# A change to a kernel

A Trainium2 kernel in raw Bass. Each change is traced through the code before it is run; then its result is given, and at the end why.

## The inputs

From the reference program:

~~~python
kernel_name = 'mk_seq_preln_d2_jaxref_r4_8d7461'
~~~

The reference program's inputs, by name, type and shape:

~~~text
L0_attn_X: float32 [8, 512, 256]
L0_attn_w_G: float32 [8, 4, 256]
L0_attn_b_G: float32 [8, 4]
L0_attn_w_K: float32 [8, 64, 256]
L0_attn_w_V: float32 [8, 64, 256]
L0_attn_w_Q: float32 [8, 64, 256]
L0_attn_w_O: float32 [512, 256]
L0_attn_init_K_rec: float32 [4, 32, 64]
L0_attn_init_V_rec: float32 [4, 32, 64]
L0_ffn_ln1_weight: float32 [256]
L0_ffn_ln1_bias: float32 [256]
L0_ffn_ln2_weight: float32 [256]
L0_ffn_ln2_bias: float32 [256]
L0_ffn_qkv_weight: float32 [384, 256]
L0_ffn_proj_weight: float32 [256, 256]
L0_ffn_router_weight: float32 [256, 8]
L0_ffn_moe_w1: float32 [8, 256, 512]
L0_ffn_moe_w2: float32 [8, 512, 256]
L1_attn_WQ: float32 [16, 16, 256]
L1_attn_WK: float32 [16, 16, 256]
L1_attn_WV: float32 [16, 16, 256]
L1_attn_WO: float32 [256, 256]
L1_attn_gamma: float32 [256]
L1_attn_beta: float32 [256]
L1_ffn_w_gate: int32 [768, 256]
L1_ffn_w_up: int32 [768, 256]
L1_ffn_w_down: int32 [256, 768]
~~~

## The kernel

This version passes the check below. Parts that the changes do not touch are left out, as marked.

~~~python
from contextlib import ExitStack
import numpy as np
import concourse.bass as bass
from concourse import mybir
F32 = mybir.dt.float32
BF16 = mybir.dt.bfloat16
F16 = mybir.dt.float16
I32 = mybir.dt.int32
U32 = mybir.dt.uint32
ALU = mybir.AluOpType
ACT = mybir.ActivationFunctionType
AX = mybir.AxisListType
P = 128
NB, T, D = 8, 512, 256
NT = NB * T // P
TS = T // P
KC = D // P
# ... lines 18 to 24 left out
QKVW = NKV * (QG + 2) * HD
# ... lines 26 to 35 left out
    def __init__(self, eng, sem, base=0):
        self.eng, self.sem, self.base, self.n = eng, sem, base, 0
    def step(self, ins):
        self.n += 1
        ins.then_inc(self.sem, 1)
        self.eng.wait_ge(self.sem, self.base + self.n)
# ... lines 42 to 47 left out
def pass_gate(k, eng):
    eng.sem_inc(k.gates_passed, 1)
# ... lines 50 to 53 left out
    def sb(self, ctx, name, shape, dt=F32):
        return ctx.enter_context(self.nc.sbuf_tensor(name, shape, dt))
    def ps(self, ctx, name, shape, dt=F32):
        return ctx.enter_context(self.nc.psum_tensor(name, shape, dt))
    def sem(self, ctx, name):
        s = ctx.enter_context(self.nc.semaphore(name))
        if ctx is self.stage:
            self.stage_sems.append(s)
        return s
# ... lines 63 to 67 left out
def build(nc, a, out):
    k = Kernel(nc, a, out)
    with ExitStack() as ctx:
# ... lines 71 to 74 left out
        k.ident = k.sb(ctx, "ident", [P, P])
# ... lines 76 to 93 left out
        with ExitStack() as c2:
            k.HS = k.sb(c2, "HS", [P, NT, D])
# ... lines 96 to 150 left out
def setup(k, following):
    nc, a = k.nc, k.a
    with ExitStack() as ctx:
# ... lines 154 to 159 left out
        def _(sp):
            load_x(k, sp, 0)
            sp.dma_start(k.ident[:, :], a["ident"]).then_inc(const, 16)
# ... lines 163 to 190 left out
def recurrence(k, w, following):
# ... lines 192 to 196 left out
    with ExitStack() as ctx:
# ... lines 198 to 206 left out
        AT = k.sb(ctx, "AT", [P, 2, E0, P])
# ... lines 208 to 264 left out
            def step(i, s, has):
                if has(1):
                    stored(Tile(i, s, 1))
                if has(0):
                    deal(Tile(i, s, 0))
# ... lines 270 to 280 left out
        def _(pool):
# ... lines 282 to 297 left out
            def opened_at(c):
                pool.wait_ge(at_evac, c.t + 1 + 1)
                pool.wait_ge(scan_done, c.t + 1)
                nc.gpsimd.tensor_tensor(seed[:, c.x, :, :], firsts(AT[:, c.x, :, :]), ikv[:, :, c.u * NG:(c.u + 1) * NG],
# ... lines 302 to 304 left out
                nc.gpsimd.tensor_tensor(firsts(AT[:, c.x, :, :]), none, none, ALU.mult).then_inc(opened, 1)
            def step(i, s, has):
                if has(-1):
                    spread(Tile(i, s, -1))
                if has(0):
                    opened_at(Tile(i, s, 0))
                if isinstance(i, int) and i * TS + s in roots_at:
                    for n in roots_at[i * TS + s]:
                        roots(n)
# ... lines 314 to 316 left out
        def _(pe):
            pe.sem_inc(c_ready, 2)
            for _ in range(10):
                pe.matmul(psA[:, 0, :], k.ident[:, :], k.ident[:, :], start=True, stop=True)
            def turned(c):
                pe.wait_ge(xn_ready, c.t + 1)
                pe.wait_ge(t_evac, c.t)
                for h in range(KC):
                    mm = pe.transpose(psT[:, h, :], XN[:, c.x, h * P:(h + 1) * P], k.ident[:, :])
# ... lines 326 to 345 left out
            def decays_turned(c):
                pe.wait_ge(a_made, c.t + 1)
                pe.wait_ge(at_evac, c.t + 1)
                for e in range(E0):
                    mm = pe.transpose(psA[:, e, :], bc(A[:, c.x, e:e + 1], [P, P]), k.ident[:, :])
                mm.then_inc(a_ready, 1)
            def step(i, s, has):
                if has(0):
                    keys_values(Tile(i, s, 0))
                if has(1):
                    turned(Tile(i, s, 1))
                if has(-2):
                    sums(Tile(i, s, -2))
                if has(0):
                    decays_turned(Tile(i, s, 0))
            stream(pe, step)
        @block.scalar
        def _(act):
            act.sem_inc(kv_evac, NP)
            act.sem_inc(at_evac, 1)
            def kept(c, n):
# ... lines 367 to 370 left out
                nc.scalar.copy(KV[:, c.x, h0:h1, 0:P],
                               psKV[n][:, 0:(h1 - h0) * P].rearrange("p (h d) -> p h d", d=P)).then_inc(kv_evac, 1)
            def turned(c):
                act.wait_ge(t_ready, c.t + 1)
                act.wait_ge(xt_stored[c.u], c.i * 16 + 16)
                nc.scalar.copy(XT[:, c.u, :, :], psT).then_inc(t_evac, 1)
# ... lines 377 to 379 left out
            def decays(c):
                act.wait_ge(a_ready, c.t + 1)
                act.wait_ge(scan_done, c.t + 1)
                nc.scalar.activation(AT[:, c.x, :, :], psA[:, :, :], ACT.Relu).then_inc(at_evac, 1)
            def step(i, s, has):
                if has(0):
                    exponential(Tile(i, s, 0))
                    for n in range(NP):
                        kept(Tile(i, s, 0), n)
                if has(1):
                    turned(Tile(i, s, 1))
                if has(0):
                    decays(Tile(i, s, 0))
            stream(act, step)
        @block.vector
        def _(dve):
# ... lines 396 to 433 left out
            def scan(c):
# ... lines 435 to 439 left out
                for e in range(E0):
                    out = k.Rec[:, bass.ds(c.i, 1), L0 + c.u * P:L0 + (c.u + 1) * P, e].rearrange("p a t -> p (a t)")
                    scan = nc.vector.tensor_tensor_scan(out, AT[:, c.x, e, :], psC[c.x][:, e, :], 0.0, ALU.mult, ALU.add)
                scan.then_inc(scan_done, 1)
            def step(i, s, has):
                if has(0):
                    gate_sums(Tile(i, s, 0))
                if has(2):
                    if not isinstance(i, int) and s == TS - 2:
                        dve.wait_ge(x_root, len(groups))
                    normed(Tile(i, s, 2))
                if has(0):
                    gates(Tile(i, s, 0))
                if has(-2):
                    scan(Tile(i, s, -2))
                t = i * TS + s if isinstance(i, int) else None
                if t == -1:
                    measured(groups[1])
                    statistics(1)
                if t in (0, 1, 2):
                    measured(range(2 * TS * (t + 1), 2 * TS * (t + 2)))
                if t == TS - 1:
                    statistics(2)
            stream(dve, step)
def window_attention(k, w):
# ... lines 465 to 478 left out
    with ExitStack() as ctx:
# ... lines 480 to 535 left out
        def _(pool):
# ... lines 537 to 546 left out
            def fetch_next(t):
                pool.wait_ge(b_ready, t * MADE + (LAST_V + 1 - MADE))
                pool.wait_ge(masked, t)
                pass_gate(k, pool)
                fetch(t)
            def cover_next(t):
                pool.wait_ge(r_ready, t + 1)
                pass_gate(k, pool)
# ... lines 555 to 560 left out
            def step(j, s, late):
                if b1 := lagging(j, s, late, 1):
                    normed(b1)
                if late < 0 or not isinstance(j, int) or j < NB // 2 - 1:
                    b = At(j, s, 0)
                    if late >= 0 and b.q == NQ - 3:
                        fetch_next(b.t + 2)
                    if late >= 0 and b.q == NQ - 1:
                        pool.wait_ge(n_done, b.g)
                        cover_next(b.t + 2)
# ... lines 571 to 579 left out
        def _(pe):
# ... lines 581 to 585 left out
            def make(t, n, bank=psB, banks=1):
# ... lines 587 to 594 left out
                else:
                    pe.wait_ge(r_ready, t + 1)
                    for q in range(4 * part, min(4 * part + 4, NQ + 1)):
                        mm = pe.transpose(bank[:, q % 4 * P:(q % 4 + 1) * P],
                                          R[:, q * QB:(q + 1) * QB, :].rearrange("d t e -> d (t e)"), k.ident[:, :])
                mm.then_inc(b_ready, 1)
            def scores(b):
# ... lines 602 to 605 left out
                pass_gate(k, pe)
# ... lines 607 to 612 left out
            def transposes(b):
# ... lines 614 to 616 left out
                for n in range(2 * KEYS // P):
                    mm = pe.transpose(psP[b.q % 2][:, n, :], both[:, n * P:(n + 1) * P], k.ident[:, :])
# ... lines 619 to 636 left out
            def step(j, s, late):
                if late >= 0:
                    b = At(j, s, 0)
                    scores(b)
                if b2 := lagging(j, s, late, 2):
                    transposes(b2)
                if b3 := lagging(j, s, late, 3):
                    values(b3)
                b4 = lagging(j, s, late, 4)
                if b4 and b4.q % 4 == 3:
                    project(b4, 0)
                b5 = lagging(j, s, late, 5)
                if b5 and b5.q % 4 == 3:
                    project(b5, 1)
                if late >= 0 and b.q in made_at and b.following:
                    make(b.t + 1, order.index(made_at[b.q]))
# ... lines 653 to 656 left out
        def _(act):
# ... lines 658 to 660 left out
            def made(t, r, n, bank=psB):
                what, part = order[n]
                act.wait_ge(b_ready, t * MADE + n + 1)
                if what == "Q":
                    pair, half = part // 2, part % 2
                    for x in range(2):
                        ins = nc.scalar.copy(QT[r][0:DK, half * NQ:(half + 1) * NQ, 2 * pair + x, :],
                                             bank[x * DK:(x + 1) * DK, 0:T // 2].rearrange("d (b t) -> d b t", b=NQ))
                else:
                    w = min(4, NQ + 1 - 4 * part)
                    ins = nc.scalar.copy(V[r][:, 4 * part:4 * part + w, :],
# ... lines 672 to 680 left out
            def turned(b):
                act.wait_ge(o_ready, b.g + 1 + 2)
                act.wait_ge(z_ready, b.t * TS + b.q // 4 + 1)
                nc.scalar.copy(YT[:, :, b.q * QB:(b.q + 1) * QB],
                               psO[b.q % 2][:, 0:P].rearrange("p (h t) -> p h t", h=4)).then_inc(y_evac, 1)
            def step(j, s, late):
                if late >= 0:
                    b = At(j, s, 0)
                    exponentials(b)
                if b3 := lagging(j, s, late, 3):
                    turned(b3)
                if late >= 0 and b.q in made_at and b.following:
                    made(b.t + 1, 1 - b.r, order.index(made_at[b.q]))
# ... lines 694 to 697 left out
        def _(dve):
# ... lines 699 to 724 left out
            def add(b):
# ... lines 726 to 730 left out
                pass_gate(k, dve)
                nc.vector.bn_stats(k.BST[:, bass.ds(n, 1), :].rearrange("p a c -> p (a c)"), x).then_inc(z_added, 1)
            def step(j, s, late):
                if b1 := lagging(j, s, late, 1):
                    inverted(b1)
                if late >= 0:
                    maxima(At(j, s, 0))
                if b2 := lagging(j, s, late, 2):
                    turned(b2)
                b6 = lagging(j, s, late, 6)
                if b6 and b6.q % 4 == 3:
                    add(b6)
            turns(dve, step, 6)
def position_attention(k):
    nc, a = k.nc, k.a
    S = NB
    G = 4
    def units(rows):
        return [(s, t, min(t + G, s + 1)) for s in rows for t in range(0, s + 1, G)]
    own_rows_s, own_rows_v = (S - 1,), (S - 1,)
    score_units = units([s for s in range(S) if s not in own_rows_s])
    value_units = units([s for s in range(S) if s not in own_rows_v])
    own_scores, own_values = units(own_rows_s), units(own_rows_v)
    NU = len(score_units)
    NO = len(own_values)
    assert NU == len(value_units) == 10 and NO == len(own_scores) == 2
    parts = ((0, S // 2, S // 2), (S // 2, S, S))
    NI = TS * S
    EARLY, FIRST = 16, 20
    with ExitStack() as ctx:
        k.open_stage(ctx)
        wqkv = k.sb(ctx, "wqkv", [P, KC, QKVW])
        lnqw, lnqb = k.sb(ctx, "ln1w", [P, KC]), k.sb(ctx, "ln1b", [P, KC])
        xmean, xvar, xtmp = k.sb(ctx, "x_mean", [P, NT]), k.sb(ctx, "x_var", [P, NT]), k.sb(ctx, "x_tmp", [P, NT])
        roots = k.sb(ctx, "x_roots", [P, 2, NT])
        shifts = k.sb(ctx, "x_shifts", [P, 2, NT])
        XQ = k.sb(ctx, "q_XN", [P, 4, D])
        XQT = k.sb(ctx, "q_XT", [P, 2, KC, P])
        wp = k.sb(ctx, "wp", [P, KC, D])
        wr = k.sb(ctx, "wr", [P, KC, NE])
        lnw, lnb = k.sb(ctx, "rl_w", [P, KC]), k.sb(ctx, "rl_b", [P, KC])
        sc = k.sb(ctx, "sc", [P, S, S, NH])
        PRs = k.sb(ctx, "a_PR", [P, 2, S, S, NH])
        mx = k.sb(ctx, "a_mx", [P, S, NH])
        prodS = k.sb(ctx, "prodS", [P, 3, G, D])
        prodV = k.sb(ctx, "prodV", [P, 3, G, D])
        ownS = k.sb(ctx, "ownS", [P, G, D])
        ownV = k.sb(ctx, "ownV", [P, NO, G, D])
        AT = k.sb(ctx, "o_AT", [P, 2, KC, P])
        mean, var = k.sb(ctx, "o_mean", [P, S]), k.sb(ctx, "o_var", [P, S])
        tmp, rstd = k.sb(ctx, "o_tmp", [P, S]), k.sb(ctx, "o_rstd", [P, S])
        shift = k.sb(ctx, "o_shift", [P, S])
        scaled = k.sem(ctx, "a_scaled")
        spare = k.sb(ctx, "o_spare", [P, 1])
        XN = k.sb(ctx, "o_XN", [P, 4, D])
        XT = k.sb(ctx, "o_XT", [P, 2, KC, P])
        psA = [k.ps(ctx, f"o_psA{s}", [P, KC, P]) for s in range(2)]
        psH = [k.ps(ctx, f"o_psH{s}", [P, QKVW]) for s in range(2)]
        psQ = k.ps(ctx, "q_psQ", [P, QKVW])
        psT = [k.ps(ctx, f"o_psT{s}", [P, KC, P]) for s in range(2)]
        psL = k.ps(ctx, "o_psL", [P, S, NE])
        weights, steps = k.sem(ctx, "a_weights"), k.sem(ctx, "a_steps")
        s_made, s_summed = k.sem(ctx, "a_s_made"), k.sem(ctx, "a_s_summed")
        sub_ready, exp_ready, p_ready = k.sem(ctx, "a_sub"), k.sem(ctx, "a_exp"), k.sem(ctx, "a_p")
        v_made, v_used = k.sem(ctx, "a_v_made"), k.sem(ctx, "a_v_used")
        own_made, own_used = k.sem(ctx, "a_own_made"), k.sem(ctx, "a_own_used")
        a_evac = k.sem(ctx, "a_a_evac")
        h_ready, h_added = k.sem(ctx, "a_h_ready"), k.sem(ctx, "a_h_added")
        var_ready, root = k.sem(ctx, "a_var_ready"), k.sem(ctx, "a_root")
        xn_ready, t_ready, t_evac = k.sem(ctx, "a_xn_ready"), k.sem(ctx, "a_t_ready"), k.sem(ctx, "a_t_evac")
        l_ready, l_copied = k.sem(ctx, "a_l_ready"), k.sem(ctx, "a_l_copied")
        best_found = k.sem(ctx, "a_best_found")
        q_weights, x_steps, x_var_ready = k.sem(ctx, "q_weights"), k.sem(ctx, "x_steps"), k.sem(ctx, "x_var_ready")
        x_root, x_scaled = k.sem(ctx, "x_root"), k.sem(ctx, "x_scaled")
# ... lines 805 to 810 stand in the diff
        def turns(eng, turn):
            turn(0, True, False, False)
            turn(1, True, True, False)
            for i in range(2, TS):
                turn(i, True, True, True)
            turn(TS, False, True, True)
            turn(TS + 1, False, False, True)
        def token_tile(m):
            return m // S + m % S * TS
        def q_bank(m):
            return (psQ, psH[0], psH[1])[m % 3] if m < EARLY else psQ
        def micro_steps(i, s):
            if i == 0:
                return range(FIRST) if s == 0 else ()
            if i == 1:
                return range(FIRST + 2 * s, min(FIRST + 2 * s + 2, NI + 2))
            return ()
        def row(s, bt):
            return k.QKV[:, bass.ds(bt + s * TS, 1), :].rearrange("p a (g c) -> p (a g) c", g=NKV)
        def fwd(x):
            return x.rearrange("p (g j d) -> p g j d", g=NKV, j=QG)
        def score_product(eng, dst, bt, s, t):
            q = row(s, bt)[:, :, 0:QG * HD].rearrange("p g (j d) -> p g j d", j=QG)
            kk = row(t, bt)[:, :, QG * HD:QG * HD + HD].unsqueeze(2)
            return eng.tensor_tensor(fwd(dst), q, bc(kk, [P, NKV, QG, HD]), ALU.mult)
        def value_product(eng, dst, bt, s, t):
            v = row(t, bt)[:, :, QG * HD + HD:].unsqueeze(2)
            p = PRs[:, bt % 2, s, t, :].rearrange("p (g j) -> p g j", g=NKV).unsqueeze(3)
            return eng.tensor_tensor(fwd(dst), bc(p, [P, NKV, QG, HD]), bc(v, [P, NKV, QG, HD]), ALU.mult)
        @block.sync
        def _(sp):
            sp.dma_start(wqkv[:, :, :], a["qkv1"].rearrange("(k p) n -> p k n", p=P)).then_inc(q_weights, 16)
            sp.dma_start(lnqw[:, :], a["ln1w"]).then_inc(q_weights, 16)
            sp.dma_start(lnqb[:, :], a["ln1b"]).then_inc(q_weights, 16)
            sp.dma_start(wp[:, :, :], a["proj"].rearrange("(k p) n -> p k n", p=P)).then_inc(weights, 16)
            sp.dma_start(wr[:, :, :], a["router"].rearrange("(k p) n -> p k n", p=P)).then_inc(weights, 16)
            sp.dma_start(lnw[:, :], a["ln2w"]).then_inc(weights, 16)
            sp.dma_start(lnb[:, :], a["ln2b"]).then_inc(weights, 16)
            for x in range(4):
                sp.sem_inc(row_stored[x], 16)
            with sp.Fori(0, TS) as j:
                for s in range(S):
                    sp.wait_ge(xn_ready, j * S + s + 1)
                    sp.dma_start(k.rows_dram[bass.ds(j * P + s * T, P), :], XN[:, s % 4, :]).then_inc(row_stored[s % 4], 16)
            for x in range(4):
                sp.wait_ge(row_stored[x], 16 + 16 * TS * S // 4)
        @block.gpsimd
        def _(pool):
            k.clear_finished()
            def turn(i, entering, leaving, last):
                for m in range(NU + 1):
                    if entering and m < NU:
                        s, t0, t1 = score_units[m]
                        pool.wait_ge(q_copied, i * S + s + 1)
                        pool.wait_ge(s_summed, i * NU + m + 1)
                        pass_gate(k, pool)
                        for t in range(t0, t1):
                            ins = score_product(nc.gpsimd, prodS[:, (i * NU + m) % 3, t - t0, :], i, s, t)
                        ins.then_inc(s_made, 1)
                    n = m - 1
                    if leaving and n >= 0:
                        s, t0, t1 = value_units[n]
                        pool.wait_ge(p_ready, (i - 1) * 2 + (1 if s < S // 2 else 2))
                        pool.wait_ge(v_used, i * NU - NU + n + 1)
                        pass_gate(k, pool)
                        for t in range(t0, t1):
                            ins = value_product(nc.gpsimd, prodV[:, ((i - 1) * NU + n) % 3, t - t0, :], i - 1, s, t)
                        ins.then_inc(v_made, 1)
            turns(pool, turn)
        @block.tensor
        def _(pe):
            pe.sem_inc(v_used, 3)
            pe.sem_inc(own_used, NO)
            for _ in range(14):
                pe.matmul(psA[0][:, 0, :], k.ident[:, :], k.ident[:, :], start=True, stop=True)
            pe.wait_ge(q_weights, 48)
            def turned_in(m):
                if m < EARLY:
                    pe.wait_ge(xq_by_dve, m + 1)
                else:
                    pe.wait_ge(xq_by_act, m - EARLY + 1)
                if m >= 2:
                    pe.wait_ge(qt_evac, (m - 1) * KC)
                for c in range(KC):
                    mm = pe.transpose(psT[m % 2][:, c, :], XQ[:, m % 4, c * P:(c + 1) * P], k.ident[:, :])
                mm.then_inc(qt_ready, 1)
            def projected_in(m):
                pe.wait_ge(qt_evac, (m + 1) * KC)
                if m >= EARLY:
                    pe.wait_ge(q_copied, m)
                elif m >= 3:
                    pe.wait_ge(q_copied, m - 2)
                for c in range(KC):
                    mm = pe.matmul(q_bank(m)[:, :], XQT[:, m % 2, c, :], wqkv[:, c, :], start=(c == 0), stop=(c == KC - 1))
                mm.then_inc(q_ready, 1)
            def attended(j, s):
                pe.wait_ge(a_evac, j * S + s + 1)
                own = s in own_rows_v
                us = own_values if own else value_units
                for n, (s_, t0, t1) in enumerate(us):
                    if s_ != s:
                        continue
                    pe.wait_ge(own_made if own else v_made, j * len(us) + n + 1)
                    src = ownV[:, n, :, :] if own else prodV[:, (j * NU + n) % 3, :, :]
                    w = t1 - t0
                    if j == TS - 1 and not own:
                        pe.wait_ge(v_folded, n + 1)
                        w = (w + 1) // 2
                    for t in range(w):
                        for c in range(KC):
                            mm = pe.matmul(psA[s % 2][:, c, :], src[:, t, c * P:(c + 1) * P], k.ident[:, :],
                                           start=(t0 + t == 0 and c == 0), stop=(t1 == s + 1 and t == w - 1 and c == KC - 1),
                                           skip_group_check=True)
# ... lines 924 to 932 stand in the diff
                pe.wait_ge(t_evac, (j * S + s) * KC + KC)
                for c in range(KC):
                    mm = pe.transpose(psT[s % 2][:, c, :], XN[:, s % 4, c * P:(c + 1) * P], k.ident[:, :])
                mm.then_inc(t_ready, 1)
            def logits(j, s):
                pe.wait_ge(t_evac, (j * S + s) * KC + KC + 2 * KC)
                if s == 0:
                    pe.wait_ge(l_copied, j + 1)
                for c in range(KC):
                    mm = pe.matmul(psL[:, s, :], XT[:, s % 2, c, :], wr[:, c, :],
                                   start=(s == 0 and c == 0), stop=(s == S - 1 and c == KC - 1), skip_group_check=True)
                mm.then_inc(l_ready, 1)
            def turn(i, entering, leaving, last):
                if i == 1:
                    pe.wait_ge(weights, 64)
                    pe.wait_ge(q_copied, EARLY)
                for s in range(S + 4):
                    for m in micro_steps(i, s):
                        if m < NI:
                            turned_in(m)
                        if 1 <= m <= NI:
                            projected_in(m - 1)
                    if leaving and s < S:
                        attended(i - 1, s)
                    if leaving and 1 <= s <= S:
                        project(i - 1, s - 1)
                    if last and 3 <= s < S + 3:
                        turned(i - 2, s - 3)
                    if last and s >= 4:
                        logits(i - 2, s - 4)
            turns(pe, turn)
        @block.scalar
        def _(act):
# ... lines 966 to 971 stand in the diff
            act.wait_ge(q_weights, 48)
            def normed_in(m):
                t = token_tile(m)
                act.wait_ge(x_scaled, 2)
                act.wait_ge(qt_ready, m - 3)
                nc.scalar.activation(XQ[:, m % 4, :], k.X[:, t, :], ACT.Identity, bias=shifts[:, 1, t:t + 1],
                                     scale=roots[:, 1, t:t + 1]).then_inc(xq_by_act, 1)
            def turned_in(m):
                act.wait_ge(qt_ready, m + 1)
                if m >= 2:
                    act.wait_ge(q_ready, m - 1)
                for c in range(KC):
                    nc.scalar.activation(XQT[:, m % 2, c, :], psT[m % 2][:, c, :], ACT.Identity, bias=lnqb[:, c:c + 1],
                                         scale=lnqw[:, c:c + 1]).then_inc(qt_evac, 1)
            def copied(m):
                act.wait_ge(q_ready, m + 1)
                nc.scalar.copy(k.QKV[:, token_tile(m), :], q_bank(m)[:, :]).then_inc(q_copied, 1)
            def exponential(i, part):
                s0, s1, t1 = parts[part]
                act.wait_ge(sub_ready, i * 2 + part + 1)
                x = PRs[:, i % 2, s0:s1, 0:t1, :].rearrange("p s t h -> p s (t h)")
                nc.scalar.activation(x, x, ACT.Exp, scale=0.25).then_inc(exp_ready, 1)
            def residual(j, s):
                t = j + s * TS
# ... lines 996 to 1001 stand in the diff
                act.wait_ge(row_stored[s % 4], j * 32 + (s // 4 * 16 + 16))
                hs = k.HS[:, bass.ds(j + s * TS, 1), :].rearrange("p a c -> p (a c)")
                nc.scalar.activation(XN[:, s % 4, :], hs, ACT.Identity, bias=shift[:, s:s + 1],
                                     scale=rstd[:, s:s + 1]).then_inc(xn_ready, 1)
            def turn(i, entering, leaving, last):
                if i == 1:
                    act.wait_ge(weights, 64)
                if last:
                    act.wait_ge(var_ready, i - 1)
                    nc.scalar.activation(var[:, :], var[:, :], ACT.Sqrt).then_inc(root, 1)
                for s in range(S + 3):
                    if last and s < S:
                        normed(i - 2, s)
                    if entering and i and s == 3:
                        exponential(i, 0)
                    for m in micro_steps(i, s):
                        if i == 0 and m == 13:
                            exponential(i, 0)
                        if EARLY <= m < NI:
                            normed_in(m)
                        if 1 <= m <= NI:
                            turned_in(m - 1)
                        if m >= 2:
                            copied(m - 2)
                    if leaving and s < S:
                        residual(i - 1, s)
                    if entering and s == S - 2:
                        exponential(i, 1)
                    if leaving and s < S:
                        j, own = i - 1, s in own_rows_v
                        n = sum(s_ <= s for s_, _, _ in (own_values if own else value_units))
# ... lines 1033 to 1038 stand in the diff
                        act.wait_ge(l_ready, j * S + s2 + 1)
                        for c in range(KC):
                            nc.scalar.activation(XT[:, s2 % 2, c, :], psT[s2 % 2][:, c, :], ACT.Identity,
                                                 bias=lnb[:, c:c + 1], scale=lnw[:, c:c + 1]).then_inc(t_evac, 1)
                if last:
                    act.wait_ge(l_ready, j * S + S + 2)
                    nc.scalar.copy(k.LG[:, :, bass.ds(j, 1), :].rearrange("p s a e -> p s (a e)"),
                                   psL[:, :, :]).then_inc(l_copied, 1)
            turns(act, turn)
# ... lines 1048 to 1054 stand in the diff
            def by_t(x, part):
                s0, s1, t1 = parts[part]
                return x[:, s0:s1, 0:t1, :].rearrange("p s t h -> p s h t")
            def each(part):
                s0, s1, t1 = parts[part]
                return mx[:, s0:s1, :], [P, s1 - s0, NH, t1]
            def summed(src, s, t0, t1):
                return nc.vector.tensor_reduce(sc[:, s, t0:t1, :], src[:, 0:t1 - t0, :].rearrange(
                    "p t (h d) -> p t h d", d=HD), AX.X, ALU.add)
            def own_score(i, n, ch):
                s, t0, t1 = own_scores[n]
                dve.wait_ge(q_copied, i * S + S)
                for t in range(t0, t1):
                    m = ch.mark(score_product(nc.vector, ownS[:, t - t0, :], i, s, t))
                ch.after(m)
                ch.step(summed(ownS, s, t0, t1))
            def own_value(j, n):
                s, t0, t1 = own_values[n]
                dve.wait_ge(own_used, j * NO + n + 1)
                pass_gate(k, dve)
                for t in range(t0, t1):
                    ins = value_product(nc.vector, ownV[:, n, t - t0, :], j, s, t)
                ins.then_inc(own_made, 1)
            def folded(j, n):
                s, t0, t1 = value_units[n]
                w, kept = t1 - t0, (t1 - t0 + 1) // 2
                x = prodV[:, (j * NU + n) % 3, :, :]
                dve.wait_ge(v_made, j * NU + n + 1)
                if w == 1:
                    dve.sem_inc(v_folded, 1)
                else:
                    nc.vector.tensor_tensor(x[:, 0:w - kept, :], x[:, 0:w - kept, :], x[:, kept:w, :],
                                            ALU.add).then_inc(v_folded, 1)
            def probabilities(j, part, ch):
                PR = PRs[:, j % 2, :, :, :]
                row, shape = each(part)
                dve.wait_ge(exp_ready, j * 2 + part + 1)
                ch.step(nc.vector.tensor_reduce(row, by_t(PR, part), AX.X, ALU.add))
                ch.step(nc.vector.reciprocal(row, row))
                nc.vector.tensor_tensor(by_t(PR, part), by_t(PR, part), bc(row.unsqueeze(3), shape),
                                        ALU.mult).then_inc(p_ready, 1)
                dve.wait_ge(p_ready, j * 2 + part + 1)
            def maxima(i, part, ch):
                PR = PRs[:, i % 2, :, :, :]
                row, shape = each(part)
                dve.wait_ge(s_summed, i * NU + (4 if part == 0 else NU) + 3)
                ch.step(nc.vector.tensor_reduce(row, by_t(sc, part), AX.X, ALU.max))
                if i >= 2:
                    dve.wait_ge(v_made, (i - 1) * NU)
                    dve.wait_ge(own_made, (i - 1) * NO)
                nc.vector.tensor_tensor(by_t(PR, part), by_t(sc, part), bc(row.unsqueeze(3), shape),
# ... lines 1106 to 1119 stand in the diff
                dve.wait_ge(root, j + 1)
                dve.wait_ge(xn_ready, j * S) if not (isinstance(j, int) and j == 0) else None
                ch.step(nc.vector.reciprocal(rstd[:, :], var[:, :]))
                nc.vector.scalar_tensor_tensor(shift[:, :], mean[:, :], -1.0, rstd[:, :], ALU.mult, ALU.mult).then_inc(scaled, 1)
            def chosen(n):
                if n == 0:
                    dve.wait_ge(l_copied, TS - 1 + 1)
                for m in range(n * (TS - 1), (n + 1) * (TS - 1)):
                    t = m // (TS - 1) * TS + m % (TS - 1)
                    nc.vector.max(k.best[:, t, :], k.LG[:, t // TS, t % TS, :]).then_inc(best_found, 1)
                dve.wait_ge(best_found, (n + 1) * (TS - 1))
# ... lines 1131 to 1137 stand in the diff
            def turn(i, entering, leaving, last):
                before = ENTER * min(i, TS) + LEAVE * max(i - 1, 0) if isinstance(i, int) else i * (ENTER + LEAVE) - LEAVE
                before = before + (i - 2) * LAST if last else before
                ch = Chain(dve, steps, before + 1)
                for n in range(NU):
                    if entering:
                        s, t0, t1 = score_units[n]
                        dve.wait_ge(s_made, i * NU + n + 1)
                        summed(prodS[:, (i * NU + n) % 3, :, :], s, t0, t1).then_inc(s_summed, 1)
                        if i == 0 and n < EARLY - S:
                            normed_in(S + n)
                        own_at = own_score_at if i else own_score_first
                        if n in own_at:
                            own_score(i, own_at[n], ch)
                    if leaving and n == 0:
                        probabilities(i - 1, 1, ch)
                    if last and n == 0:
                        for s in (S - 4, S - 3):
                            add(i - 2, s, ch)
                    if last and n == 1:
                        for s in (S - 2, S - 1):
                            add(i - 2, s, ch)
                    if last and n == 2:
                        statistics(i - 2, ch)
                    if entering and n == 3:
                        maxima(i, 0, ch)
                    if entering and n == 7:
                        probabilities(i, 0, ch)
                    if leaving and n in own_value_at:
                        own_value(i - 1, own_value_at[n])
                    if last and not leaving and n >= 2:
                        chosen(n - 2)
                    if leaving and not entering:
                        folded(i - 1, n)
                    if leaving and n in add_at:
                        add(i - 1, add_at[n], ch)
                if entering:
                    maxima(i, 1, ch)
                assert ch.n == ENTER * entering + LEAVE * leaving + LAST * last, ch.n
            def normed_in(m):
                t = token_tile(m)
                if m >= 4:
                    dve.wait_ge(qt_ready, m - 3)
                nc.vector.tensor_scalar(XQ[:, m % 4, :], k.X[:, t, :], xmean[:, t:t + 1], roots[:, 1, t:t + 1],
                                        ALU.subtract, ALU.mult).then_inc(xq_by_dve, 1)
            def double_norm():
                ch = Chain(dve, x_steps)
                me, mo, ve, vo = k.BST[:, :, 1], k.BST[:, :, 4], k.BST[:, :, 2], k.BST[:, :, 5]
                m1 = ch.mark(nc.vector.tensor_tensor(xtmp[:, :], me, mo, ALU.subtract))
                m2 = ch.mark(nc.vector.tensor_tensor(xvar[:, :], ve, vo, ALU.add))
                m3 = ch.mark(nc.vector.tensor_tensor(xmean[:, :], me, mo, ALU.add))
                ch.after(m1)
                m4 = ch.mark(nc.vector.tensor_tensor(xtmp[:, :], xtmp[:, :], xtmp[:, :], ALU.mult))
                ch.after(m3)
                ch.mark(nc.vector.tensor_scalar(xmean[:, :], xmean[:, :], 0.5, None, ALU.mult))
                ch.after(m4)
                ch.step(nc.vector.scalar_tensor_tensor(xvar[:, :], xtmp[:, :], D / 4.0, xvar[:, :], ALU.mult, ALU.add))
                nc.vector.tensor_scalar(roots[:, 1, :], xvar[:, :], (1.0 + EPS) / D, EPS * EPS, ALU.mult,
                                        ALU.add).then_inc(x_var_ready, 1)
# ... lines 1197 to 1209 left out
def route(k, following, next_w):
# ... lines 1211 to 1214 left out
    with ExitStack() as ctx:
        k.open_stage(ctx)
        before = k.sb(ctx, "before", [P, P])
# ... lines 1218 to 1250 left out
        def warm(pe, times):
            for n in range(times):
                pe.matmul(psW[:, :], before[:, :], k.ident[:, :], start=True, stop=True)
# ... lines 1254 to 1386 left out
def experts(k, weights):
    nc, a = k.nc, k.a
    CH = 2 * P
    NCH = CAP // CH
    with ExitStack() as ctx:
# ... lines 1392 to 1399 left out
        psH = [[k.ps(ctx, f"e_psH{s}{h}", [P, 2, CH]) for h in range(2)] for s in range(2)]
# ... lines 1401 to 1405 left out
        h_ready, h_done = k.sem(ctx, "e_h_ready"), k.sem(ctx, "e_h_done")
# ... lines 1407 to 1428 left out
        def _(pool):
            assert NE == NB
            for g in range(NE * NCH):
# ... lines 1432 to 1437 left out
                if g % NCH == NCH - 1:
                    i = g // NCH
                    x = k.X[:, i * TS:(i + 1) * TS, :]
                    nc.gpsimd.tensor_tensor(x, x, k.HS[:, i * TS:(i + 1) * TS, :], ALU.add)
        @block.tensor
        def _(pe):
            pe.sem_inc(y_ready, N)
            pe.sem_inc(x_ready, 2)
            for n in range(24):
                pe.matmul(psX[:, 0, 0:P], k.ident[:, :], k.ident[:, :], start=True, stop=True)
            def turn(i, c):
                pe.wait_ge(x_loaded[c % 2], i * (32 * N // 2) + 32 * (c // 2 + 1))
                pe.wait_ge(x_evac, (i * N + c) * 2 + 2)
                for j in range(2):
                    for kc in range(KC):
                        mm = pe.transpose(psX[:, kc, j * P:(j + 1) * P], XE[:, c % 2, j, kc * P:(kc + 1) * P], k.ident[:, :])
                mm.then_inc(x_ready, 1)
            def hidden(i, c):
# ... lines 1456 to 1459 left out
                for half in range(2):
                    pe.wait_ge(h_done, (i * N + c) * 2 + half + 1)
                    for m in range(2):
                        for kc in range(KC):
                            f = (half * 2 + m) * P
                            mm = pe.matmul(psH[c % 2][half][:, m, :], w1[:, s, kc, f:f + P], XT[:, c % 2, kc, :],
                                           start=(m == 0 and kc == 0), stop=(m == 1 and kc == KC - 1), skip_group_check=True)
                    mm.then_inc(h_ready, 1)
# ... lines 1468 to 1485 left out
        def _(act):
# ... lines 1487 to 1493 left out
            for g in range(ALL):
                act.wait_ge(y_ready, g + 1 + N - 2)
                for half in range(2):
                    act.wait_ge(h_ready, g * 2 + half + 1)
                    nc.scalar.activation(HT[:, g % 2, 2 * half:2 * half + 2, :], psH[g % 2][half][:, :, :],
# ... lines 1499 to 1559 left out
def retention_swiglu(k, w):
# ... lines 1561 to 1563 left out
    with ExitStack() as ctx:
# ... lines 1565 to 1632 left out
        FIRST, LAST = -3, NT + 4
        def stream(eng, step):
# ... lines 1635 to 1641 left out
            for g in range(NT - TS, LAST):
# ... lines 1643 to 1660 left out
        def _(pe):
            pe.wait_ge(weights, 16 * 10)
            for n in range(44):
                pe.matmul(psK[:, 0, 0, :], causal[:, :], k.ident[:, :], start=True, stop=True)
# ... lines 1665 to 1676 left out
            def turn(x, f):
                if x:
                    pe.wait_ge(xn_ready, x.g + 1)
                    for h in range(KC):
                        mm = pe.transpose(psK[:, 0, h, :], XN[:, x.x, h * P:(h + 1) * P], k.ident[:, :])
                if f:
                    pe.wait_ge(fn_ready, f.g + 1)
                    for h in range(KC):
                        mm = pe.transpose(psK[:, 1, h, :], FN[:, f.x, h * P:(h + 1) * P], k.ident[:, :])
# ... lines 1686 to 1693 left out
            def inverses_turned(c):
                pe.wait_ge(inv_spread, c.g + 1)
                pe.wait_ge(st_done, c.g + 3)
                for h in range(KC):
                    heads = spread[:, h * (P // DH):(h + 1) * (P // DH), :].rearrange("p h d -> p (h d)")
                    mm = pe.transpose(psInv[:, h, :], heads, k.ident[:, :])
# ... lines 1700 to 1743 left out
            def turn_qk(c):
                pe.wait_ge(rot_ready, c.g + 2)
                for h in range(KC):
                    pe.transpose(psK[:, 0, h, :], Kr[:, c.s, h * P:(h + 1) * P], k.ident[:, :])
                for h in range(KC):
                    mm = pe.transpose(psK[:, 1, h, :], Qr[:, h * P:(h + 1) * P], k.ident[:, :])
# ... lines 1750 to 1770 left out
            def step(i, s, has):
                new, one, two, three = Chunk(i, s, 0), Chunk(i, s, -1), Chunk(i, s, -2), Chunk(i, s, -3)
                if has(-1):
                    scores(one, has(-4))
                if has(1) or has(-3):
                    if has(0) and not has(-1):
                        pe.wait_ge(tr_evac, turned_by(new.g - 1))
                    turn(Chunk(i, s, 1) if has(1) else None, three if has(-3) else None)
                if has(0):
                    project_qk(new, has(-4))
                if has(-2):
                    inverses_turned(two)
                if has(-3):
                    gate_up(three, 0, one if has(-1) else None)
                if has(-1):
                    from_state(one, two if has(-2) else None)
                    from_chunk(one)
                if has(-2):
                    out(two, has(-3))
                if has(-1) and not one.ends:
                    to_state(one)
                if has(0):
                    pe.wait_ge(tr_evac, turned_by(new.g)) if has(1) or has(-3) else None
                    turn_qk(new)
                if has(-3):
                    gate_up(three, 1, one if has(-1) else None)
                if has(-1):
                    variances(one, new if has(0) else None)
                if has(0):
                    project_v(new, two if has(-2) else None)
                if has(-3):
                    down(three, one if has(-1) else None)
            stream(pe, step)
        @block.scalar
        def _(act):
            nc.scalar.activation(SG[:, 1, 0:1], k.ident[:, 0:1], ACT.Silu).then_inc(sg_done, 2)
# ... lines 1807 to 1809 left out
            def turned(g, x, f):
                act.wait_ge(tr_ready, turned_by(g))
                if x:
                    ins = nc.scalar.copy(XT[:, x.x, :, :], psK[:, 0, :, :])
                if f:
                    ins = nc.scalar.copy(FT[:, :, :], psK[:, 1, :, :])
# ... lines 1816 to 1825 left out
            def result_read(c):
                act.wait_ge(r_ready, c.g + 1)
                nc.scalar.copy(R[:, c.x, :, :], psR).then_inc(r_read, 1)
            def keys_turned(c):
# ... lines 1830 to 1833 left out
                nc.scalar.copy(QT[:, c.x, :, :], psK[:, 1, :, :]).then_inc(x_evac, 1)
            def values(c):
                act.wait_ge(v_ready, c.g + 1)
                nc.scalar.copy(V[:, c.x, :], psV).then_inc(v_evac, 1)
                act.wait_ge(v_evac, c.g + 1)
                for par in range(2):
                    def side(x):
                        return x.rearrange("p (g h d) -> p g h d", h=2, d=DH)[:, :, par, :]
                    ins = nc.scalar.copy(side(Vpar[par][:, c.x, :]), side(V[:, c.x, :]))
                ins.then_inc(vpar_ready, 1)
            def inverse_spread(c):
                act.wait_ge(inverse_done, c.g + 1)
                nc.scalar.copy(spread[:, :, :], bc(inv[:, :].unsqueeze(2), [P, H1, DH])).then_inc(inv_spread, 1)
            def step(i, s, has):
                new, one, two, three = Chunk(i, s, 0), Chunk(i, s, -1), Chunk(i, s, -2), Chunk(i, s, -3)
                if has(1) or has(-3):
                    turned(new.g, Chunk(i, s, 1) if has(1) else None, three if has(-3) else None)
                if has(-2):
                    scaled(two)
                if has(-3):
                    gates(three, 0)
                if has(-1):
                    result_read(one)
                if has(0):
                    keys_turned(new)
                if has(-3):
                    gates(three, 1)
                if has(0):
                    values(new)
                if has(-1):
                    inverse_spread(one)
            stream(act, step)
        @block.gpsimd
        def _(pool):
# ... lines 1868 to 1871 left out
            def gathered(c):
# ... lines 1873 to 1881 left out
                pass_gate(k, pool)
# ... lines 1883 to 1905 left out
            def step(i, s, has):
                if has(3):
                    gathered(Chunk(i, s, 3))
                if isinstance(i, int) and i * TS + s == -2:
                    nc.gpsimd.memset(mhalves[:, :], -0.5).then_inc(stat_set, 1)
                    pool.wait_ge(stat_set, 2)
                if has(0):
                    rotated(Chunk(i, s, 0))
                if has(-1):
                    squared(Chunk(i, s, -1))
                if has(2) or has(-2):
                    row_roots(i * TS + s)
                if isinstance(i, int) and i * TS + s == -2:
                    rest_of_opening()
                if has(-1):
                    group_roots(Chunk(i, s, -1))
            stream(pool, step)
        @block.vector
        def _(dve):
# ... lines 1925 to 1976 left out
            def measured(c, which, counted):
                nc.vector.bn_stats(bst[:, which, :], row(k.X, c.g)).then_inc(bst_done, 1)
                dve.wait_ge(bst_done, counted)
                pass_gate(k, dve)
                return nc.vector.bn_aggr(stat[:, which, :], bst[:, which:which + 1, :])
            def added(c):
# ... lines 1983 to 1985 left out
                pass_gate(k, dve)
# ... lines 1987 to 2010 left out
            def step(i, s, has):
                new, one, two, three = Chunk(i, s, 0), Chunk(i, s, -1), Chunk(i, s, -2), Chunk(i, s, -3)
                next_two = Chunk(i, s, 2)
                measures, _ = counted(i, s, has)
                g = i * TS + s
                if has(-4):
                    down_added(Chunk(i, s, -4))
                if has(-1):
                    for r in range(4):
                        mask(one, r)
                if has(-2):
                    result(two)
                if has(0):
                    rotate(new)
                if has(-3):
                    hidden(three, 0)
                if has(2):
                    arrived(next_two, 0)
                    arrived(next_two, 1)
                if has(-2):
                    added(two)
                    measures += 1
                    ins = measured(two, 1, measures)
                if has(-1):
                    carry_on(one)
                if has(2):
                    dve.wait_ge(rows_used, next_two.g + 1 + 2)
                    pass_gate(k, dve)
                    measures += 1
                    ins = measured(next_two, 0, measures)
                if has(2) or has(-2):
                    ins.then_inc(stat_step, 1)
                    dve.wait_ge(stat_step, g + 3)
                    nc.vector.tensor_scalar(spread_of[:, :], stat[:, :, 1], EPS, None, ALU.add).then_inc(var_ready, 1)
                if has(-3):
                    hidden(three, 1)
                if has(-1):
                    variances_read(one)
                if has(2) or has(-2):
                    dve.wait_ge(ln_root, g + 3)
                if has(-2):
                    norm(two, 1, FN, fn_ready)
                if has(2):
                    norm(next_two, 0, XN, xn_ready)
            stream(dve, step)
def lay_out(x):
# ... lines 2057 to 2065 left out
    c["ident"] = np.eye(P, dtype=np.float32)
# ... lines 2067 to 2129 left out
~~~

## The check

Each version is built for the chip and then run in the instruction-level simulator with its race detector on. The run must end, and the outputs must be finite and agree with the reference within bounds. A version can fail by a data race, a semaphore race, a deadlock, NaN or inf, wrong values, a read of memory that it has not written, or a refusal by the build. The simulator fills memory that was never written with NaN and refuses most reads of bytes that still belong to an earlier tile. The race detector takes semaphore waits and drains, with what follows from them, as order. Queue order serves between TensorE's matmuls and transposes, except in the row-tile case below; on another engine it does not order a compute instruction's write after an earlier compute instruction's read, whatever the distance. It also counts as data races, when nothing orders them, two engines on one PSUM bank and 32-partition quadrant, reads included; two matmuls from different row tiles of one tiling mode into one bank and quadrant; and two Pool instructions in which different Q7 cores both read or both write the same 16 partitions, the cores being counted from each operand's start partition. A wait on an engine's compute instruction covers its earlier compute instructions. Most reads of SBUF or PSUM bytes last written under another tensor's name are refused, padding included.

## Change 1, to the kernel above

~~~diff
--- before.py
+++ after.py
@@ -805,6 +805,7 @@
         xq_by_dve, xq_by_act = k.sem(ctx, "q_xn_by_dve"), k.sem(ctx, "q_xn_by_act")
         qt_ready, qt_evac = k.sem(ctx, "q_t_ready"), k.sem(ctx, "q_t_evac")
         q_ready, q_copied = k.sem(ctx, "q_ready"), k.sem(ctx, "q_copied")
+        h_copied = k.sem(ctx, "a_h_copied")
         hs_made, v_folded = k.sem(ctx, "a_hs_made"), k.sem(ctx, "a_v_folded")
         row_stored = [k.sem(ctx, f"a_row_stored{x}") for x in range(4)]
         block = ctx.enter_context(nc.Block())
@@ -924,9 +925,11 @@
                     mm.then_inc(own_used if own else v_used, 1)
             def project(j, s):
                 pe.wait_ge(a_evac, j * S + s + 1 + 2)
-                pe.wait_ge(h_added, j * S + s + 1)
+                pe.wait_ge(h_copied, j * S + s + 1)
+                pe.wait_ge(hs_made, j * S + s + 1)
+                pe.matmul(psH[s % 2][:, 0:D], k.ident[:, :], k.HS[:, j + s * TS, :], start=True, stop=False)
                 for c in range(KC):
-                    mm = pe.matmul(psH[s % 2][:, 0:D], AT[:, s % 2, c, :], wp[:, c, :], start=(c == 0), stop=(c == KC - 1))
+                    mm = pe.matmul(psH[s % 2][:, 0:D], AT[:, s % 2, c, :], wp[:, c, :], start=False, stop=(c == KC - 1))
                 mm.then_inc(h_ready, 1)
             def turned(j, s):
                 pe.wait_ge(xn_ready, j * S + s + 1)
@@ -966,6 +969,7 @@
             act.sem_inc(a_evac, 2)
             act.sem_inc(t_evac, 2 * KC)
             act.sem_inc(l_copied, 1)
+            act.sem_inc(h_copied, 2)
             act.wait_ge(x_var_ready, 2)
             nc.scalar.activation(roots[:, :, :], roots[:, :, :], ACT.Sqrt).then_inc(x_root, 1)
             nc.scalar.activation(spare[:, :], k.mhalf[:, 0:1], ACT.Exp)
@@ -996,6 +1000,9 @@
                 act.wait_ge(x_scaled, 2)
                 nc.scalar.activation(k.HS[:, t, :], k.X[:, t, :], ACT.Identity, bias=shifts[:, 0, t:t + 1],
                                      scale=roots[:, 0, t:t + 1]).then_inc(hs_made, 1)
+            def summed_copied(j, s):
+                act.wait_ge(h_ready, j * S + s + 1 + 2)
+                nc.scalar.copy(k.HS[:, j + s * TS, :], psH[s % 2][:, 0:D]).then_inc(h_copied, 1)
             def normed(j, s):
                 act.wait_ge(scaled, j + 1)
                 act.wait_ge(t_ready, j * S + s + 1)
@@ -1033,6 +1040,8 @@
                         act.wait_ge(own_used if own else v_used, j * (NO if own else NU) + n + (NO if own else 3))
                         act.wait_ge(h_ready, j * S + s + 1)
                         nc.scalar.copy(AT[:, s % 2, :, :], psA[s % 2][:, :, :]).then_inc(a_evac, 1)
+                    if leaving and 1 <= s <= S:
+                        summed_copied(i - 1, s - 1)
                     if last and s >= 3:
                         j, s2 = i - 2, s - 3
                         act.wait_ge(t_ready, j * S + s2 + 1 + 4)
@@ -1048,7 +1057,6 @@
         @block.vector
         def _(dve):
             dve.sem_inc(s_summed, 3)
-            dve.sem_inc(h_added, 2)
             dve.sem_inc(h_ready, 2)
             dve.sem_inc(t_ready, 4)
             dve.sem_inc(l_ready, 2)
@@ -1106,14 +1114,11 @@
                                         ALU.subtract).then_inc(sub_ready, 1)
                 dve.wait_ge(sub_ready, i * 2 + part + 1)
             def add(j, s, ch):
-                dve.wait_ge(h_ready, j * S + s + 1 + 2)
+                dve.wait_ge(h_copied, j * S + s + 1 + 2)
                 hs = k.HS[:, bass.ds(j + s * TS, 1), :].rearrange("p a c -> p (a c)")
-                dve.wait_ge(hs_made, j * S + s + 1)
-                ch.step(nc.vector.tensor_tensor(hs, hs, psH[s % 2][:, 0:D], ALU.add))
-                pass_gate(k, dve)
                 nc.vector.bn_stats(k.BST[:, bass.ds(j + s * TS, 1), :].rearrange("p a c -> p (a c)"), hs).then_inc(h_added, 1)
             def statistics(j, ch):
-                dve.wait_ge(h_added, j * S + S + 2)
+                dve.wait_ge(h_added, j * S + S)
                 bst = k.BST[:, :, :].rearrange("p (s t) w -> p s t w", t=TS)[:, :, bass.ds(j, 1), :].rearrange(
                     "p s a w -> p s (a w)")
                 stats_steps(nc, ch, bst, mean[:, :], var[:, :], tmp[:, :], var_ready)
@@ -1131,7 +1136,7 @@
                 for m in range(n * (TS - 1), (n + 1) * (TS - 1)):
                     t = m // (TS - 1) * TS + m % (TS - 1)
                     nc.vector.max_index(k.bidx[:, t, :], k.best[:, t, :], k.LG[:, t // TS, t % TS, :])
-            ENTER, LEAVE, LAST = S + NO + 2 + 2, S - 4 + 2, 4 + 6 + 1
+            ENTER, LEAVE, LAST = S + NO + 2 + 2, 2, 6 + 1
             own_score_at, own_value_at = {1: 0, 4: 1}, {2: 0, 6: 1}
             own_score_first = {8: 0, 9: 1}
             add_at = {4: 0, 5: 1, 6: 2, 7: 3}
~~~

### Trace

1. Hunks in order.
 - New semaphore `h_copied`.
 - PE `project`: `h_added` wait becomes `h_copied`; `hs_made` wait added; an identity matmul of `k.HS[:, j + s * TS, :]` opens the group in `psH[s % 2][:, 0:D]`; the `wp` matmuls take `start=False`.
 - ACT: `act.sem_inc(h_copied, 2)`.
 - ACT: new `summed_copied` (psH to HS, increments `h_copied`).
 - ACT: its call after the AT copy, for `1 <= s <= S`.
 - DVE: `dve.sem_inc(h_added, 2)` gone.
 - DVE `add`: waits `h_copied`; loses the add, its chain step, the `hs_made` wait and `pass_gate`. `statistics` waits `j * S + S`.
 - `LEAVE` and `LAST` each shrink by 4.

2. Operands. With NT = 32, TS = 4, S = 8, HS is fp32 `[P, 32, 256]`. `turns` uses Python integers 0 to 5, so `j + s * TS` is a plain index, 0 to 31. The new matmul has stationary `ident` [128,128], moving [128,256] fp32 in SBUF, output 256 fp32 columns = 1024 bytes of one bank. `ident.T @ HS` is HS itself. The new ACT copy reads PSUM and writes fp32 SBUF, which that engine may do.

3. Does the group accumulate properly? The identity matmul has `start=True, stop=False`, c=0 has neither, c=1 has `stop=True`. All three cover the same 256 columns and 128 partitions. The Trainium skill's PSUM page says the first matmul clears the written-bits and overwrites, then later ones add where the bits are set. The result is HS + AT·wp, the old sum in another rounding order. No other group opens in that bank between these three instructions.

4. Is psH free before being restarted? Let g = j*8+s. `h_copied` has base 2, so `>= g + 1` asks for g-1 copies, tiles 0 to g-2. For g=0 and g=1 the base serves; g=2 needs copy 0; g=31 needs copies through 29. Bank s%2 was last used by g-2. The early QKV use of psH[0] and psH[1] ends with `pe.wait_ge(q_copied, EARLY)` at i == 1, before the first project. ACT reads only tile g after `h_ready >= g + 3`, base 2, so g+1 projections. PE's next write of that bank needs the copy. No PE-ACT collision on the bank.

5. Who writes HS before PE reads it? `residual` writes tile g and increments `hs_made`, in g order, base 0; PE waits g+1. The overwrite by `summed_copied(g)` follows `h_ready`, which is on the last matmul of tile g and covers the identity read. The earlier ACT write of HS(g) reaches the copy through `hs_made`, PE, `h_ready`, so the same-engine write-write pair is ordered too.

6. Later readers of HS. DVE `bn_stats` waits `h_copied >= g + 3`: g+1 copies. ACT `normed(j, s)` reads what ACT itself wrote, so a semaphore path is needed: `scaled >= j + 1` comes from DVE after `statistics`, after `h_added`, after the eight `h_copied` waits. Tile 7 of j is copied in the s=8 iteration, within `range(S + 3)`. Ordered.

7. Does removing the DVE step expose BST? `bn_stats` writes column j+s*TS; `double_norm` read BST before its own chain waits, notably `ch.after(m3)` and `ch.after(m4)`, long before turn 1. `statistics(j)` reads only columns of j; add(j+1, ...) writes others. Its wait `j * 8 + 8` with base 0: at j=0, turn 2, four adds of turn 1 plus four at n=0,1 give 8. At j=3, turn 5, 32. Nothing of j+1 has to count: at j=1 in turn 3, h_added is 8 + 4 + 4 = 16 exactly. The count is right.

8. Chain totals. LEAVE turns now step only in `probabilities(i-1, 1)`: two steps. LAST: the old 4+6+1 loses the four adds, leaving 6 of `stats_steps` and one reciprocal, 7. `before` at i=4 is 4*14+3*2+2*7 and matches the steps issued. The assertion holds if 6 was right before. The `pass_gate` loss changes only `gates_passed`; no printed line waits on it, and the one wait before `bn_stats` remains.

9. Deadlock between PE and ACT? ACT iteration s runs normed, micro steps, residual(s), AT copy(s), summed_copied(s-1), evacuation of s-3. PE iteration s runs micro steps, attended(s), project(s-1), turned(s-3), logits(s-4). summed_copied(s-1) needs project(s-1), which needs a_evac of s-1 (ACT iteration s-1), residual(s-1), and copy s-3 (ACT iteration s-2). All lie earlier. attended(s) needs AT copy s-2. PE micro steps of s+1 need ACT after iteration s, which needs only PE iteration s. logits(s-4) needs the ACT evacuation at iteration s-1, which now stands behind summed_copied(s-2), supplied in PE iteration s-1. No cycle.

10. DVE now depends on ACT. add(i-1, 3) at n=7 needs ACT iteration 4, hence AT copy(4), value units 0 to 5. Pool issues unit 5 at m=6 after score unit 6, whose wait `s_summed >= i*10+7` with base 3 asks for four sums of this turn, DVE n=3. Part 1 probabilities come at n=0; ACT's exponential at s=3 needs maxima at n=3. ACT blocks on DVE's turn-end maxima only at s=6, past iteration 4. In turn 4, `folded(5)` is issued at n=5, before add 3 at n=7; add 0 at n=4 needs units 0 and 1 only. add(i-2, 7) at turn i n=1 needs ACT iteration 8 of turn i-1, for which exponential(i-1, 1) needs maxima at the end of DVE turn i-1. That is already behind.

11. Semaphore bases. `h_copied` gets 2 from ACT before any of its copies, an atomic increment. `h_ready` gets 2 from DVE; reaching 3 without it would need three projections, and project 2 waits for copy 0, which itself waits for `h_ready >= 3`. At g=0 one PE increment plus DVE's 2 is the only way to 3. No wait can be met by the wrong increments. The clearing helper is not printed, but `k.sem` registers the new name with the stage like its neighbours.

12. Weighing: the riskiest new access is ACT overwriting HS(g), which PE reads and ACT wrote earlier; `act.wait_ge(h_ready, j * S + s + 1 + 2)` orders both. The other exposure, the new ACT-to-DVE dependence, shows no cycle in any turn. The different fp32 rounding could only matter for a near-tie in routing. The forecast is that it passes.

Verdict before the run: it passes the check (chance of passing: 88 in 100).

### Result

The version failed with a semaphore race.

~~~text
SemaphoreRace: DVE (I-10536) increments semaphore 202:a_v_folded from 5 to 6 and is not ordered after PE (I-9110)'s wait for it >= 4, which can be met by DVE (I-10530) (incremented it to 4) and also by this update: on hardware the wait may pass after either.
~~~

## Trying a fix

PE's wait for 4 is `pe.wait_ge(v_folded, n + 1)` for unit 3. The increment to 4 rides on `folded(3)`'s `tensor_tensor`; the one to 6 is `folded(5)`, a bare `dve.sem_inc(v_folded, 1)` because unit 5 has w = 1. Pool's `v_used` wait orders `folded(5)` only after PE's use of unit 2, so neither that wait nor the counted increment precedes it. Before the change, `add` at n = 4, called after `folded(4)`, waited in `ch.step` on a later DVE instruction, covering folds 3 and 4. Removing the `ch.step` line set the fault off. The bare increment has to follow all earlier folds. Waiting on `v_folded` itself supplies this without restoring the add. `folded(0)`, the only other w = 1 unit, has no predecessor.

~~~diff
--- before.py
+++ after.py
@@ -1090,4 +1090,6 @@
                 dve.wait_ge(v_made, j * NU + n + 1)
                 if w == 1:
+                    if n:
+                        dve.wait_ge(v_folded, n)
                     dve.sem_inc(v_folded, 1)
                 else:
~~~

Folding happens only in the turn for j = 3, and `v_folded` starts at 0, so n = 5 waits for exactly the five earlier increments, all already issued by DVE; no deadlock follows. PE's waits for 4 and 5 then have their counted increments ahead of the sixth. `steps` totals stay as they are. The remaining risk is another order the removed chain steps supplied; `mean`, `BST` and `ownV` still have waits. Chance of passing: 85 in 100.

The patched version passed the check.

The run confirms that the race on `v_folded` is gone and that no second fault shows in the check; the patched version was not run on a chip. The patch cures the fault: the bare increment now follows the five folds counted before it. The identity matmul and ACT's copy stay. What it gives up is DVE running on past unit 5 while earlier folds are in flight.

## Why change 1 failed

The deciding rule is a settled point of the check: an increment that a wait did not count but that could meet it is safe only if it is ordered after the wait or after the increments that the wait counted. A bare `sem_inc` had neither order here; the `ch.step` wait in `add` had supplied the second.

The Trainium skill's PSUM page says that a sequencer semaphore op waits only for earlier instructions to be dispatched. So a chip could let PE read a half-folded `prodV`: finite wrong sums (not run).

The trace in hindsight. Step 8 went wrong. What it said of the `pass_gate` loss, that it "changes only `gates_passed`", is true, but "the one wait before `bn_stats` remains" passed over the completion wait inside the removed `ch.step`. It recounted the chain totals but did not list what that wait had held back besides the HS add.

Step 10 reached the spot: "`folded(5)` is issued at n=5, before add 3 at n=7". It tested only for deadlock and did not open `folded` to see the bare increment there. Step 11's "No wait can be met by the wrong increments" examined `h_copied` and `h_ready` and left `v_folded` out. Step 12 inherited that gap.

The printed code sufficed: the widths of `value_units`, the two forms of increment, `add_at = {4: 0, ...}`, and PE's `pe.wait_ge(v_folded, n + 1)`. The counts in steps 4, 7 and 8 hold on recount.

To carry over. When a change removes a completion wait on an engine, look for later bare `sem_inc` calls on that engine's queue. For each wait that such an increment could meet but that does not count it, check that it is still ordered after that wait, or after the increments that the wait counts.
